# GNN residual-norm kernel: basis products shared between two engines, mask-based placement of message halves, and a reworked load and clear prologue

A Trainium2 kernel in raw Bass, reviewed for correctness before it was run.

## The reference

~~~python
import numpy as np
import jax
import jax.numpy as jnp
def _softmax(x, axis=-1):
    return jax.nn.softmax(x, axis=axis)
def _gelu(x):
    return jax.nn.gelu(x, approximate=True)
def _silu(x):
    return jax.nn.silu(x)
def _sigmoid(x):
    return jax.nn.sigmoid(x)
def _layernorm(x, axis=-1, eps=1e-05):
    m = jnp.mean(x, axis=axis, keepdims=True)
    v = jnp.var(x, axis=axis, keepdims=True)
    return (x - m) / jnp.sqrt(v + eps)
def _scatter_add(tgt, idx, src, axis=0):
    return tgt.at[idx].add(src)
def _segment_sum(src, seg, n):
    return jax.ops.segment_sum(src, seg, n)
kernel_name = 'mk_gnn_resnorm_d1_gnn_r32_19520d'
def setup_inputs(seed: int=0):
    np.random.seed(seed)
    _w = jnp.asarray
    def _rec_inputs():
        import jax
        import jax.numpy as jnp
        _gk = jax.random.key(seed)
        x = -0.0008691 + 1 * jax.random.normal(jax.random.fold_in(_gk, 1), (3125, 64), jnp.float32)
        _s = jax.random.randint(jax.random.fold_in(_gk, 2), (25000,), 0, 3125, jnp.int32)
        _d = jax.random.randint(jax.random.fold_in(_gk, 3), (25000,), 0, 3125, jnp.int32)
        _loop = jnp.arange(3125, dtype=jnp.int32)
        src = jnp.concatenate([_s, _d, _loop])
        dst = jnp.concatenate([_d, _s, _loop])
        _o = jnp.argsort(dst, stable=True)
        src = src[_o]
        dst = dst[_o]
        edge_attr_8 = -0.000153872 + 1.00011 * jax.random.normal(jax.random.fold_in(_gk, 12), (53125, 8), jnp.float32)
        return (x, src, dst, edge_attr_8)
    x, src, dst, edge_attr_8 = _rec_inputs()
    def _L0_gnn_setup():
        import jax, jax.numpy as jnp
        import numpy as np
        N_NODES = 625
        N_EDGES = 31250
        C = 64
        H = 64
        N_BASIS = 8
        key = jax.random.key(seed)
        ks = jax.random.split(key, 10)
        def glorot(k, shape):
            fan_in, fan_out = (shape[0], shape[1])
            lim = np.sqrt(6.0 / (fan_in + fan_out)).astype(np.float32)
            return jax.random.uniform(k, shape, jnp.float32, -lim, lim)
        return {'p': jax.random.normal(ks[0], (N_NODES, C), jnp.float32), 'idx_i': jax.random.randint(ks[1], (N_EDGES,), 0, N_NODES), 'idx_j': jax.random.randint(ks[2], (N_EDGES,), 0, N_NODES), 'basis': jax.random.normal(ks[3], (N_EDGES, N_BASIS), jnp.float32), 'pp_W': glorot(ks[4], (C, C)), 'pp_b': jnp.zeros((C,), jnp.float32), 'pi_W1': glorot(ks[5], (2 * C, H)), 'pi_b1': jnp.zeros((H,), jnp.float32), 'pi_W2': glorot(ks[6], (H, H * N_BASIS)), 'ii_W': glorot(ks[7], (H, C)), 'ii_b': jnp.zeros((C,), jnp.float32)}
    _L0_gnn_all = _L0_gnn_setup()
    _L0_gnn_in = {k: v for k, v in _L0_gnn_all.items() if k in ('pp_W', 'pp_b', 'pi_W1', 'pi_b1', 'pi_W2', 'ii_W', 'ii_b')}
    del _L0_gnn_all
    return {'x': x, 'src': src, 'dst': dst, 'edge_attr_8': edge_attr_8, 'L0_gnn_pp_W': _L0_gnn_in['pp_W'], 'L0_gnn_pp_b': _L0_gnn_in['pp_b'], 'L0_gnn_pi_W1': _L0_gnn_in['pi_W1'], 'L0_gnn_pi_b1': _L0_gnn_in['pi_b1'], 'L0_gnn_pi_W2': _L0_gnn_in['pi_W2'], 'L0_gnn_ii_W': _L0_gnn_in['ii_W'], 'L0_gnn_ii_b': _L0_gnn_in['ii_b']}
def reference(x, src, dst, edge_attr_8, L0_gnn_pp_W, L0_gnn_pp_b, L0_gnn_pi_W1, L0_gnn_pi_b1, L0_gnn_pi_W2, L0_gnn_ii_W, L0_gnn_ii_b):
    import jax
    import jax.numpy as jnp
    def _L0_gnn_ref(p, idx_i, idx_j, basis, pp_W, pp_b, pi_W1, pi_b1, pi_W2, ii_W, ii_b):
        import jax, jax.numpy as jnp
        import numpy as np
        N_NODES = 625
        N_EDGES = 31250
        C = 64
        H = 64
        N_BASIS = 8
        p1 = jnp.tanh(p @ pp_W + pp_b)
        pair = jnp.concatenate([p1[idx_i], p1[idx_j]], axis=-1)
        h = pair @ pi_W1 + pi_b1
        h = (h @ pi_W2).reshape(-1, H, N_BASIS)
        i1 = jnp.einsum('ecb,eb->ec', h, basis)
        i2 = jnp.tanh(i1 @ ii_W + ii_b)
        return p.at[idx_i].add(i2)
    x = _layernorm(x + _L0_gnn_ref(x, src, dst, edge_attr_8, L0_gnn_pp_W, L0_gnn_pp_b, L0_gnn_pi_W1, L0_gnn_pi_b1, L0_gnn_pi_W2, L0_gnn_ii_W, L0_gnn_ii_b), axis=-1)
    return x
_drawn_inputs = setup_inputs
def setup_inputs(seed=0):
    import zlib
    import numpy as np
    out = dict(_drawn_inputs(seed))
    spreads = {'L0_gnn_pp_b': (0.0, 0.1), 'L0_gnn_pi_b1': (0.0, 0.1), 'L0_gnn_ii_b': (0.0, 0.1)}
    factors = {}
    for name, (base, spread) in spreads.items():
        noise = np.random.default_rng([zlib.crc32(name.encode()), seed]).standard_normal(out[name].shape)
        drawn = base * np.exp(spread * noise) if base else spread * noise
        out[name] = jnp.asarray(drawn.astype(out[name].dtype))
    for name, factor in factors.items():
        out[name] = (out[name] * factor).astype(out[name].dtype)
    return out
~~~

## The kernel before

This version passed the check below.

~~~python
import concourse.bass as bass
from concourse import mybir
from contextlib import ExitStack
F32 = mybir.dt.float32
F16 = mybir.dt.float16
BF16 = mybir.dt.bfloat16
I32 = mybir.dt.int32
U32 = mybir.dt.uint32
ALU = mybir.AluOpType
ACT = mybir.ActivationFunctionType
AX = mybir.AxisListType
def gnn_residual_norm_kernel(nc, x, src, dst, basis, pp_w, pp_b, pi_w1, pi_b1, pi_w2, ii_w, ii_b, out):
    P = 128
    N, C = x.shape
    E = src.shape[0]
    NB = basis.shape[1]
    H = ii_w.shape[0]
    EPP = E // P
    TAIL = E - P * EPP
    TG = 4
    TA = 4
    TILES = EPP + 1
    GROUPS = TILES // TG
    assert TILES % (2 * TG) == 0 and TAIL <= P and C == H == 64
    HALF = (N + 1) // 2 + 1
    REST = N - HALF
    SB_COLS = HALF // 4
    assert HALF % 4 == 0 and SB_COLS <= 512
    BLK = -(-HALF // P)
    FULL = HALF // BLK
    HTAIL = (HALF - FULL * BLK, REST - FULL * BLK)
    USED = FULL + 1
    assert all(0 < n < BLK for n in HTAIL) and 96 <= FULL < P
    CHUNKS = [(lo, min(lo + 4, BLK)) for lo in range(0, BLK, 4)]
    a_table = nc.dram_tensor("a_table", (N, H), F32, kind="Internal").ap()
    b_table = nc.dram_tensor("b_table", (N, H), F32, kind="Internal").ap()
    ctx = ExitStack()
    with ctx:
        def sb(name, shape, dt=F32):
            return ctx.enter_context(nc.sbuf_tensor(name, shape, dt))
        def sem(name):
            return ctx.enter_context(nc.semaphore(name))
        bank = [ctx.enter_context(nc.psum_tensor(f"bank{i}", [P, 512], F32)) for i in range(8)]
        sums_ps = bank[0:4]
        hv_ps = bank[4:6]
        turn_ps = bank[6:8]
        index = sb("index", [P, 2, TILES], I32)
        basis_sb = sb("basis_sb", [P, TILES, NB])
        x_sb = sb("x_sb", [P, 2, BLK, C])
        w_diag = sb("w_diag", [P, 2, C])
        w1_diag = sb("w1_diag", [P, 2, 2, H])
        b1_row = sb("b1_row", [P, 2, 2, H])
        ppb_col = sb("ppb_col", [P, 1])
        w2_sb = sb("w2_sb", [H, H * NB])
        iiw_sb = sb("iiw_sb", [H, C])
        ident = sb("ident", [P, P])
        node_i = sb("node_i", [P, HALF], I32)
        node_row = sb("node_row", [P, HALF], F16)
        x_pairs = sb("x_pairs", [P, BLK, 2, C])
        x_turned = sb("x_turned", [P, BLK * P])
        p1_turned = sb("p1_turned", [P, BLK * P])
        ab_sb = sb("ab_sb", [P, 2, 2, BLK, H])
        ident16 = sb("ident16", [P, P], F16)
        w2_turned = sb("w2_turned", [H, NB, 2, H])
        v_f = sb("v_f", [P, NB * C])
        v_parts = sb("v_parts", [P, 2, NB * C], F16)
        zeros = sb("zeros", [P, 512], BF16)
        src_f = sb("src_f", [P, TILES])
        upper = sb("upper", [P, TILES])
        place = sb("place", [P, TILES, 3])
        stage = sb("stage", [P, 2, 2, TG], I32)
        rows = sb("rows", [P, 2, 2, TG, H])
        basis_g = sb("basis_g", [P, 2, TG, NB])
        place_g = sb("place_g", [P, 2, TG, 3])
        h_sb = sb("h_sb", [P, 2, TG, H])
        h_parts = sb("h_parts", [P, 2, TG, 2, H], F16)
        h_turned = sb("h_turned", [P, 2, TG, P], F16)
        prod = sb("prod", [P, 2, TG, NB + 1, C])
        z_sb = sb("z_sb", [P, 2, TG, C])
        msg = sb("msg", [P, 2, TG, C])
        split = sb("split", [P, 2, TG, 2, C], F16)
        parts = sb("parts", [P, 2, TG, 2, 2, C], F16)
        onehot = sb("onehot", [P, 2, TG, HALF], F16)
        agg = sb("agg", [P, USED * BLK])
        y = sb("y", [P, 2, BLK, C])
        sq = sb("sq", [P, 2, BLK, C])
        x_sum = sb("x_sum", [P, 2, BLK])
        xc = sb("xc", [P, 2, BLK, C])
        centre = sb("centre", [P, P])
        mean_of = sb("mean_of", [P, P])
        var = sb("var", [P, 2, BLK])
        std = sb("std", [P, 2, BLK])
        rstd = sb("rstd", [P, 2, BLK])
        eps = sb("eps", [P, 1])
        root_eps = sb("root_eps", [P, 1])
        s_index = sem("s_index")
        s_basis = sem("s_basis")
        s_iib = sem("s_iib")
        s_x = sem("s_x")
        s_w = sem("s_w")
        s_w2 = sem("s_w2")
        s_pre = sem("s_pre")
        s_ident = sem("s_ident")
        s_iota = sem("s_iota")
        s_dve = sem("s_dve")
        s_pairs = sem("s_pairs")
        s_xt = sem("s_xt")
        s_xc = sem("s_xc")
        s_p1 = sem("s_p1")
        s_th = sem("s_th")
        s_ab = sem("s_ab")
        s_abc = sem("s_abc")
        s_w2t = sem("s_w2t")
        s_w2c = sem("s_w2c")
        s_v = sem("s_v")
        s_vc = sem("s_vc")
        s_tables = sem("s_tables")
        staged = sem("staged")
        pool_turns = sem("pool_turns")
        gathered = [sem("gathered0"), sem("gathered1")]
        h_added = sem("h_added")
        h_high = sem("h_high")
        h_ready = sem("h_ready")
        h_transposed = sem("h_transposed")
        h_copied = sem("h_copied")
        hv_ready = sem("hv_ready")
        act_products = sem("act_products")
        dve_products = sem("dve_products")
        z_ready = sem("z_ready")
        activated = sem("activated")
        placed = sem("placed")
        rest_ready = sem("rest_ready")
        parts_ready = sem("parts_ready")
        onehot_ready = sem("onehot_ready")
        scattered = sem("scattered")
        sums_done = sem("sums_done")
        agg_ready = sem("agg_ready")
        agg_turned = sem("agg_turned")
        y_ready = sem("y_ready")
        s_centre = sem("s_centre")
        squared = sem("squared")
        y_var = sem("y_var")
        y_std = sem("y_std")
        y_rstd = sem("y_rstd")
        normed = sem("normed")
        stored = sem("stored")
        block = ctx.enter_context(nc.Block())
        def halves(t):
            for h in range(2):
                lo, mid = h * HALF, h * HALF + FULL * BLK
                yield h, t[lo:mid, :].rearrange("(p j) c -> p j c", j=BLK), \
                    t[mid:mid + HTAIL[h], :].rearrange("(o j) c -> o j c", o=1)
        def write_table(eng, table, i):
            for lo, hi in ((0, 4), (4, 8), (8, BLK)):
                eng.wait_ge(s_abc, (hi + 1) // 2)
                for h, whole, last in halves(table):
                    eng.dma_start(whole[:, lo:hi, :], ab_sb[0:FULL, i, h, lo:hi, :]).then_inc(s_tables, 16)
                    if lo == 0:
                        eng.dma_start(last, ab_sb[FULL:USED, i, h, 0:HTAIL[h], :]).then_inc(s_tables, 16)
        N_TABLES = 16 * 16
        @block.sync
        def _(sp):
            sp.wait_ge(s_pre, 1)
            for h, whole, last in halves(x):
                sp.dma_start(x_sb[0:FULL, h, :, :], whole).then_inc(s_x, 16)
                sp.dma_start(x_sb[FULL:USED, h, 0:HTAIL[h], :], last).then_inc(s_x, 16)
            for i, v in enumerate((src, dst)):
                sp.dma_start(index[:, i, 0:EPP], v[0:P * EPP].rearrange("(p t) -> p t", t=EPP)).then_inc(s_index, 16)
                sp.dma_start(index[0:TAIL, i, EPP:TILES], v[P * EPP:E].rearrange("(p t) -> p t", t=1)).then_inc(s_index, 16)
            write_table(sp, a_table, 0)
            sp.dma_start(basis_sb[:, 0:EPP, :], basis[0:P * EPP, :].rearrange("(p t) b -> p t b", t=EPP)).then_inc(s_basis, 16)
            sp.dma_start(basis_sb[0:TAIL, EPP, :], basis[P * EPP:E, :]).then_inc(s_basis, 16)
            for q, (lo, hi) in enumerate(CHUNKS):
                sp.wait_ge(normed, q + 1)
                for h, whole, last in halves(out):
                    sp.dma_start(whole[:, lo:hi, :], y[0:FULL, h, lo:hi, :]).then_inc(stored, 16)
                    if lo == 0:
                        sp.dma_start(last, y[FULL:USED, h, 0:HTAIL[h], :]).then_inc(stored, 16)
            sp.wait_ge(stored, 16 * (2 * len(CHUNKS) + 2))
        @block.gpsimd
        def _(pool):
            pool.memset(ident[:, :], 0.0).then_inc(s_ident, 1)
            pool.wait_ge(s_ident, 1)
            pool.affine_select(out=ident[:, :], in_=ident[:, :], compare_op=ALU.not_equal, fill=1.0,
                               base=0, pattern=[[-1, P]], channel_multiplier=1).then_inc(s_ident, 1)
            pool.iota(node_i[:, :], pattern=[[1, HALF]], base=0, channel_multiplier=0).then_inc(s_iota, 1)
            def gather(g, slot, first):
                pool.wait_ge(staged, g + 1)
                if not first:
                    pool.wait_ge(h_added, g - 1)
                pool.sem_inc(pool_turns, 1)
                for t in range(TG):
                    for i, table in enumerate((a_table, b_table)):
                        pool.indirect_dma_start(
                            rows[:, slot, i, t, :], None, table[:, :],
                            bass.IndirectOffsetOnAxis(stage[:, slot, i, t:t + 1].bitcast(U32), 0)
                        ).then_inc(gathered[slot], 16)
            pool.wait_ge(s_tables, N_TABLES)
            gather(0, 0, True)
            gather(1, 1, True)
            with pool.Fori(1, GROUPS // 2) as i:
                gather(2 * i, 0, False)
                gather(2 * i + 1, 1, False)
        @block.vector
        def _(dve):
            v = nc.vector
            step = [0]
            def chain(inst):
                step[0] += 1
                inst.then_inc(s_dve, 1)
                dve.wait_ge(s_dve, step[0])
            v.memset(x_sb[96:P, :, :, :], 0.0)
            v.memset(w_diag[:, :, :], 0.0)
            v.memset(w1_diag[:, :, :, :], 0.0)
            v.memset(b1_row[:, :, :, :], 0.0)
            v.memset(index[:, :, EPP:TILES], 0)
            v.memset(basis_sb[:, EPP, :], 0.0).then_inc(s_pre, 1)
            v.memset(place[:, EPP:TILES, :], 0.0)
            v.memset(zeros[:, :], 0.0)
            v.memset(eps[:, :], 1e-5)
            v.memset(agg[:, HALF:USED * BLK], 0.0)
            dve.wait_ge(s_x, 16 * 4)
            for lo, hi in CHUNKS:
                v.tensor_copy(x_pairs[:, lo:hi, :, :].rearrange("p j h c -> p h j c"), x_sb[:, :, lo:hi, :]).then_inc(s_pairs, 1)
            dve.wait_ge(s_ident, 2)
            v.tensor_copy(ident16[:, :], ident[:, :])
            def stage_index(g, slot):
                v.tensor_copy(stage[:, slot, :, :], index[:, :, bass.ds(TG * g, TG)]).then_inc(staged, 1)
            dve.wait_ge(s_index, 16 * 4)
            stage_index(0, 0)
            stage_index(1, 1)
            for b in range(4):
                dve.wait_ge(s_xt, b + 1)
                n = min(512, BLK * P - 512 * b)
                v.tensor_copy(x_turned[:, 512 * b:512 * b + n], bank[b][:, 0:n]).then_inc(s_xc, 1)
            dve.wait_ge(s_w, 16 * 11)
            for q in range((BLK + 1) // 2):
                dve.wait_ge(s_ab, q + 1)
                k = min(2, BLK - 2 * q)
                v.tensor_tensor(ab_sb[:, :, :, 2 * q:2 * q + k, :].rearrange("p a h j c -> p (a h) j c"),
                                bank[q][:, 0:k * 256].rearrange("p (j n c) -> p n j c", n=4, c=H),
                                b1_row[:, :, :, :].rearrange("p a h c -> p (a h) c").unsqueeze(2).to_broadcast([P, 4, k, H]),
                                ALU.add).then_inc(s_abc, 1)
            dve.wait_ge(s_w2t, 1)
            v.tensor_copy(w2_turned[:, :, :, :],
                          bank[4][0:H, :].rearrange("j (b k) -> j b k", k=H).unsqueeze(2).to_broadcast([H, NB, 2, H])
                          ).then_inc(s_w2c, 1)
            dve.wait_ge(s_v, 1)
            chain(v.tensor_copy(v_f[:, :], bank[5][:, :]))
            chain(v.tensor_copy(v_parts[:, 0, :], v_f[:, :]))
            v.tensor_tensor(v_parts[:, 1, :], v_f[:, :], v_parts[:, 0, :], ALU.subtract).then_inc(s_vc, 1)
            dve.wait_ge(s_iota, 1)
            v.tensor_copy(node_row[:, :], node_i[:, :])
            chain(v.tensor_copy(src_f[:, :], index[:, 0, :]))
            chain(v.tensor_scalar(upper[:, :], src_f[:, :], float(HALF), None, ALU.is_ge))
            for rows_of, cols in ((slice(0, P), slice(0, EPP)), (slice(0, TAIL), slice(EPP, TILES))):
                v.scalar_tensor_tensor(out=place[rows_of, cols, 0], in0=upper[rows_of, cols], scalar=-float(HALF),
                                       in1=src_f[rows_of, cols], op0=ALU.mult, op1=ALU.add)
                v.tensor_scalar(place[rows_of, cols, 1], upper[rows_of, cols], -1.0, 1.0, ALU.mult, ALU.add)
                last = v.tensor_copy(place[rows_of, cols, 2], upper[rows_of, cols])
            chain(last)
            chain(v.memset(mean_of[:, :], 0.0))
            for h in range(2):
                last = v.memset(mean_of[64 * h:64 * h + 64, C * h:C * h + C], 1.0 / C)
            chain(last)
            v.tensor_tensor(centre[:, :], ident[:, :], mean_of[:, :], ALU.subtract).then_inc(s_centre, 1)
            chain(v.tensor_reduce(x_sum[:, :, :], x_sb[:, :, :, :], axis=AX.X, op=ALU.add))
            chain(v.scalar_tensor_tensor(out=xc[:, :, :, :].rearrange("p h j c -> p (h j) c"),
                                         in0=x_sum[:, :, :].rearrange("p h j -> p (h j)").unsqueeze(2).to_broadcast([P, 2 * BLK, C]),
                                         scalar=-1.0 / C, in1=x_sb[:, :, :, :].rearrange("p h j c -> p (h j) c"),
                                         op0=ALU.mult, op1=ALU.add))
            chain(v.tensor_scalar(xc[:, :, :, :], xc[:, :, :, :], 2.0, None, ALU.mult))
            dve.wait_ge(s_basis, 16 * 2)
            dve.wait_ge(s_iib, 16 * 2 * TG)
            def take_h(g, pair, slot, stage_next):
                dve.wait_ge(gathered[slot], 2 * TG * 16 * (pair + 1))
                if stage_next:
                    stage_index(g + 2, slot)
                v.tensor_tensor(h_sb[:, slot, :, :], rows[:, slot, 0, :, :], rows[:, slot, 1, :, :],
                                ALU.add).then_inc(h_added, 1)
                v.tensor_copy(basis_g[:, slot, :, :], basis_sb[:, bass.ds(TG * g, TG), :])
                dve.wait_ge(h_added, g + 1)
                v.tensor_copy(h_parts[:, slot, :, 0, :], h_sb[:, slot, :, :]).then_inc(h_high, 1)
                dve.wait_ge(h_high, g + 1)
                v.tensor_tensor(h_parts[:, slot, :, 1, :], h_sb[:, slot, :, :], h_parts[:, slot, :, 0, :],
                                ALU.subtract).then_inc(h_ready, 1)
            def sum_products(g, slot):
                if TA < TG:
                    dve.wait_ge(hv_ready, TG * (g + 1))
                for t in range(TA, TG):
                    v.tensor_tensor(prod[:, slot, t, 0:NB, :], hv_ps[t % 2][:, :].rearrange("p (b c) -> p b c", c=C),
                                    basis_g[:, slot, t, :].unsqueeze(2).to_broadcast([P, NB, C]),
                                    ALU.mult).then_inc(dve_products, 1)
                dve.wait_ge(act_products, TA * (g + 1))
                if TA < TG:
                    dve.wait_ge(dve_products, g + 1)
                v.tensor_reduce(z_sb[:, slot, :, :], prod[:, slot, :, :, :].rearrange("p t b c -> p t c b"),
                                axis=AX.X, op=ALU.add).then_inc(z_ready, 1)
            def scatter_operands(g, slot, first):
                v.tensor_copy(place_g[:, slot, :, :], place[:, bass.ds(TG * g, TG), :]).then_inc(placed, 1)
                dve.wait_ge(placed, g + 1)
                if not first:
                    dve.wait_ge(scattered, TG * (g - 1))
                for t in range(TG):
                    v.tensor_scalar(onehot[:, slot, t, :], node_row[:, :], place_g[:, slot, t, 0:1], None,
                                    ALU.is_equal).then_inc(onehot_ready, 1)
                dve.wait_ge(activated, g + 1)
                v.tensor_tensor(split[:, slot, :, 1, :], msg[:, slot, :, :], split[:, slot, :, 0, :],
                                ALU.subtract).then_inc(rest_ready, 1)
                dve.wait_ge(rest_ready, g + 1)
                for part in range(2):
                    last = v.tensor_tensor(parts[:, slot, :, part, :, :],
                                           split[:, slot, :, part, :].unsqueeze(2).to_broadcast([P, TG, 2, C]),
                                           place_g[:, slot, :, 1:3].unsqueeze(3).to_broadcast([P, TG, 2, C]),
                                           ALU.mult)
                last.then_inc(parts_ready, 1)
            take_h(0, 0, 0, True)
            for g in (1, 2, 3):
                take_h(g, g // 2, g % 2, True)
                sum_products(g - 1, 1 - g % 2)
                scatter_operands(g - 1, 1 - g % 2, g < 3)
            with dve.Fori(2, GROUPS // 2 - 1) as i:
                for slot in range(2):
                    take_h(2 * i + slot, i, slot, True)
                    sum_products(2 * i + slot - 1, 1 - slot)
                    scatter_operands(2 * i + slot - 1, 1 - slot, False)
            for g in (GROUPS - 2, GROUPS - 1):
                take_h(g, g // 2, g % 2, False)
                sum_products(g - 1, 1 - g % 2)
                scatter_operands(g - 1, 1 - g % 2, False)
            sum_products(GROUPS - 1, 1)
            scatter_operands(GROUPS - 1, 1, False)
            for b in (0, 2):
                dve.wait_ge(sums_done, b + 1)
                v.tensor_copy(agg[:, b * SB_COLS:(b + 1) * SB_COLS], sums_ps[b][:, 0:SB_COLS]).then_inc(agg_ready, 1)
            for q, (lo, hi) in enumerate(CHUNKS):
                dve.wait_ge(agg_turned, q + 1)
                v.tensor_tensor(y[0:USED, :, lo:hi, :], xc[0:USED, :, lo:hi, :],
                                bank[4 + q][0:USED, 0:(hi - lo) * P].rearrange("p (j h c) -> p h j c", h=2, c=C),
                                ALU.add).then_inc(y_ready, 1)
            for q, (lo, hi) in enumerate(CHUNKS):
                dve.wait_ge(squared, q + 1)
                v.tensor_reduce(var[0:USED, :, lo:hi], sq[0:USED, :, lo:hi, :], axis=AX.X, op=ALU.add).then_inc(y_var, 1)
            for q, (lo, hi) in enumerate(CHUNKS):
                dve.wait_ge(y_std, q + 1)
                v.reciprocal(rstd[0:USED, :, lo:hi], std[0:USED, :, lo:hi]).then_inc(y_rstd, 1)
                dve.wait_ge(y_rstd, q + 1)
                v.tensor_tensor(y[0:USED, :, lo:hi, :], y[0:USED, :, lo:hi, :],
                                rstd[0:USED, :, lo:hi].unsqueeze(3).to_broadcast([USED, 2, hi - lo, C]),
                                ALU.mult).then_inc(normed, 1)
        @block.scalar
        def _(act):
            a = nc.scalar
            act.wait_ge(s_pre, 1)
            for h in range(2):
                part = slice(64 * h, 64 * h + 64)
                act.dma_start(w_diag[part, h, :], pp_w[:, :]).then_inc(s_w, 16)
                for tab in range(2):
                    act.dma_start(w1_diag[part, tab, h, :], pi_w1[tab * C:(tab + 1) * C, :]).then_inc(s_w, 16)
                act.dma_start(ppb_col[part, :], pp_b.rearrange("(p o) -> p o", o=1)).then_inc(s_w, 16)
                act.dma_start(b1_row[:, 0, h, :], pi_b1.rearrange("(o c) -> o c", o=1).to_broadcast([P, H])).then_inc(s_w, 16)
            act.dma_start(iiw_sb[:, :], ii_w[:, :]).then_inc(s_w, 16)
            act.dma_start(w2_sb[:, :], pi_w2[:, :]).then_inc(s_w2, 16)
            act.wait_ge(s_w, 16 * 11)
            for b in range(4):
                act.wait_ge(s_p1, b + 1)
                n = min(512, BLK * P - 512 * b)
                a.activation(p1_turned[:, 512 * b:512 * b + n], bank[4 + b][:, 0:n], ACT.Tanh,
                             bias=ppb_col[:, 0:1]).then_inc(s_th, 1)
            write_table(act, b_table, 1)
            for slot in range(2):
                for t in range(TG):
                    act.dma_start(prod[:, slot, t, NB, :],
                                  ii_b.rearrange("(o c) -> o c", o=1).to_broadcast([P, C])).then_inc(s_iib, 16)
            def copy_h(g, slot):
                act.wait_ge(h_transposed, g + 1)
                a.activation(h_turned[:, slot, :, :], turn_ps[slot][:, 0:TG * P // 2].bitcast(F16).rearrange("p (t e) -> p t e", e=P),
                             ACT.Copy).then_inc(h_copied, 1)
            def products(g, slot, t):
                act.wait_ge(hv_ready, TG * g + t + 1)
                for b in range(NB):
                    last = a.activation(prod[:, slot, t, b, :], hv_ps[t % 2][:, b * C:(b + 1) * C], ACT.Copy,
                                        scale=basis_g[:, slot, t, b:b + 1])
                last.then_inc(act_products, 1)
            def messages(g, slot, first):
                act.wait_ge(z_ready, g + 1)
                if not first:
                    act.wait_ge(parts_ready, g - 1)
                a.activation(msg[:, slot, :, :], z_sb[:, slot, :, :], ACT.Tanh)
                a.activation(split[:, slot, :, 0, :], z_sb[:, slot, :, :], ACT.Tanh).then_inc(activated, 1)
            def group(g, slot, first_messages, back=True):
                copy_h(g, slot)
                for t in range(TA):
                    products(g, slot, t)
                    if t == 0 and back:
                        messages(g - 1, 1 - slot, first_messages)
            group(0, 0, True, back=False)
            for g in (1, 2, 3):
                group(g, g % 2, g < 3)
            with act.Fori(2, GROUPS // 2) as i:
                for slot in range(2):
                    group(2 * i + slot, slot, False)
            messages(GROUPS - 1, 1, False)
            a.activation(root_eps[:, :], eps[:, :], ACT.Sqrt)
            for b in (1, 3):
                act.wait_ge(sums_done, b + 1)
                a.activation(agg[:, b * SB_COLS:(b + 1) * SB_COLS], sums_ps[b][:, 0:SB_COLS], ACT.Copy).then_inc(agg_ready, 1)
            for q, (lo, hi) in enumerate(CHUNKS):
                act.wait_ge(y_ready, q + 1)
                a.activation(sq[0:USED, :, lo:hi, :], y[0:USED, :, lo:hi, :], ACT.Square).then_inc(squared, 1)
            for q, (lo, hi) in enumerate(CHUNKS):
                act.wait_ge(y_var, q + 1)
                a.activation(std[0:USED, :, lo:hi], var[0:USED, :, lo:hi], ACT.Sqrt, bias=eps[0:USED, 0:1],
                             scale=1.0 / C).then_inc(y_std, 1)
        @block.tensor
        def _(pe):
            m = nc.tensor
            pe.wait_ge(s_ident, 2)
            for j in range(BLK):
                if j % 4 == 0:
                    pe.wait_ge(s_pairs, j // 4 + 1)
                last = m.transpose(bank[j // 4][:, (j % 4) * P:(j % 4 + 1) * P],
                                   x_pairs[:, j, :, :].rearrange("p h c -> p (h c)"), ident[:, :])
                if j % 4 == 3 or j == BLK - 1:
                    last.then_inc(s_xt, 1)
            pe.wait_ge(s_w, 16 * 11)
            for b in range(4):
                pe.wait_ge(s_xc, b + 1)
                n = min(512, BLK * P - 512 * b)
                m.matmul(bank[4 + b][:, 0:n], w_diag[:, :, :].rearrange("p h c -> p (h c)"),
                         x_turned[:, 512 * b:512 * b + n], start=True, stop=True).then_inc(s_p1, 1)
            for j in range(BLK):
                pe.wait_ge(s_th, j // 4 + 1)
                last = m.matmul(bank[j // 2][:, (j % 2) * 256:(j % 2 + 1) * 256], p1_turned[:, j * P:(j + 1) * P],
                                w1_diag[:, :, :, :].rearrange("p a h c -> p (a h c)"), start=True, stop=True)
                if j % 2 == 1 or j == BLK - 1:
                    last.then_inc(s_ab, 1)
            pe.wait_ge(s_w2, 16)
            pe.wait_ge(s_abc, (BLK + 1) // 2)
            w2_b = w2_sb[:, :].rearrange("k (j b) -> k b j", b=NB)
            for b in range(NB):
                last = m.transpose(bank[4][0:H, b * H:(b + 1) * H], w2_b[:, b, :], ident[0:H, 0:H])
            last.then_inc(s_w2t, 1)
            pe.wait_ge(s_w2c, 1)
            for b in range(NB):
                last = m.matmul(bank[5][:, b * C:(b + 1) * C], w2_turned[:, b, :, :].rearrange("j d k -> j (d k)"),
                                iiw_sb[:, :], start=True, stop=True)
            last.then_inc(s_v, 1)
            for b in range(4):
                m.matmul(sums_ps[b][:, 0:SB_COLS], zeros[:, 0:P], zeros[:, 0:SB_COLS], start=True, stop=False,
                         skip_group_check=True)
            pe.wait_ge(s_vc, 1)
            def transpose_h(g, slot):
                pe.wait_ge(h_ready, g + 1)
                for t in range(TG):
                    last = m.transpose(turn_ps[slot][:, t * P // 2:(t + 1) * P // 2].bitcast(F16),
                                       h_parts[:, slot, t, :, :].rearrange("p a k -> p (a k)"), ident16[:, :])
                last.then_inc(h_transposed, 1)
            def times_v(g, slot, t, first):
                if t == 0:
                    pe.wait_ge(h_copied, g + 1)
                if TA == TG:
                    if not (first and t < 2):
                        pe.wait_ge(act_products, TG * g + t - 1)
                elif t >= 2:
                    pe.wait_ge(act_products, TA * g + t - 1)
                elif not first and t == 0:
                    pe.wait_ge(act_products, TA * g)
                elif not first:
                    pe.wait_ge(dve_products, g)
                for part in range(2):
                    last = m.matmul(hv_ps[t % 2][:, :], h_turned[:, slot, t, :], v_parts[:, part, :],
                                    start=(part == 0), stop=(part == 1))
                last.then_inc(hv_ready, 1)
            def scatter_tile(g, slot, t, close=False):
                if t == 0:
                    pe.wait_ge(parts_ready, g + 1)
                pe.wait_ge(onehot_ready, TG * g + t + 1)
                for part, b in [(p, b) for b in range(4) for p in range(2)] if close else [(p, b) for p in range(2) for b in range(4)]:
                    last = m.matmul(sums_ps[b][:, 0:SB_COLS],
                                    parts[:, slot, t, part, :, :].rearrange("p h c -> p (h c)"),
                                    onehot[:, slot, t, b * SB_COLS:(b + 1) * SB_COLS],
                                    start=False, stop=close and part == 1, skip_group_check=True)
                    if close and part == 1:
                        last.then_inc(sums_done, 1)
                if not close:
                    last.then_inc(scattered, 1)
            def group(g, slot, first=False, back=True):
                transpose_h(g, slot)
                for t in range(TG):
                    if back and t != 1:
                        scatter_tile(g - 2, slot, max(t - 1, 0))
                    times_v(g, slot, t, first)
                if back:
                    scatter_tile(g - 2, slot, TG - 1)
            for g in range(4):
                group(g, g % 2, first=g == 0, back=g >= 2)
            with pe.Fori(2, GROUPS // 2) as i:
                for slot in range(2):
                    group(2 * i + slot, slot)
            for g in range(GROUPS - 2, GROUPS):
                for t in range(TG):
                    scatter_tile(g, g % 2, t, close=(g, t) == (GROUPS - 1, TG - 1))
            pe.wait_ge(agg_ready, 4)
            pe.wait_ge(z_ready, GROUPS)
            pe.wait_ge(s_centre, 1)
            agg_by_block = agg[:, :].rearrange("p (n j) -> p j n", j=BLK)
            for j in range(BLK):
                last = m.matmul(bank[4 + j // 4][0:USED, (j % 4) * P:(j % 4 + 1) * P], agg_by_block[:, j, :],
                                centre[:, :], start=True, stop=True)
                if j % 4 == 3 or j == BLK - 1:
                    last.then_inc(agg_turned, 1)
_INS = ['x', 'src', 'dst', 'edge_attr_8', 'L0_gnn_pp_W', 'L0_gnn_pp_b', 'L0_gnn_pi_W1', 'L0_gnn_pi_b1',
        'L0_gnn_pi_W2', 'L0_gnn_ii_W', 'L0_gnn_ii_b']
def kernel(**inputs):
    import numpy as _np
    import concourse.bacc as _bacc
    from concourse import mybir as _mybir
    from concourse.bass_utils import run_bass_kernel_spmd as _run
    nc = _bacc.Bacc("TRN2", target_bir_lowering=False, num_devices=1)
    arrays, args = {}, []
    for name in _INS:
        a = _np.ascontiguousarray(inputs[name])
        arrays[f"in_{name}_dram"] = a
        args.append(nc.dram_tensor(f"in_{name}_dram", a.shape, _mybir.dt.from_np(a.dtype), kind="ExternalInput").ap())
    shape = inputs['x'].shape
    args.append(nc.dram_tensor("out_0_dram", tuple(shape), _mybir.dt.float32, kind="ExternalOutput").ap())
    gnn_residual_norm_kernel(nc, *args)
    r = _run(nc, [arrays], core_ids=[0])
    return r.results[0]["out_0_dram"]
~~~

## The change

The change relieves ScalarE in the steady loop by giving the fourth tile of each group's basis products to VectorE (`TA = 3`). It also replaces the 0/1 multiply that routes messages to the lower or upper node half with a 32-bit AND over fp16 pairs, so half as many elements are processed. The prologue starts the x loads before any clear, moves the weight clears to GpSimd, merges small weight loads, writes the tables in two chunks, and spreads `ii_b` from one loaded row by an on-chip copy.

~~~diff
--- before.py
+++ after.py
@@ -17,9 +17,9 @@
     H = ii_w.shape[0]
     EPP = E // P
     TAIL = E - P * EPP
     TG = 4
-    TA = 4
+    TA = 3
     TILES = EPP + 1
     GROUPS = TILES // TG
     assert TILES % (2 * TG) == 0 and TAIL <= P and C == H == 64
     HALF = (N + 1) // 2 + 1
@@ -30,8 +30,10 @@
     FULL = HALF // BLK
     HTAIL = (HALF - FULL * BLK, REST - FULL * BLK)
     USED = FULL + 1
     assert all(0 < n < BLK for n in HTAIL) and 96 <= FULL < P
+    TABLE_CHUNKS = ((0, 6), (6, BLK))
+    assert max(HTAIL) <= 6
     CHUNKS = [(lo, min(lo + 4, BLK)) for lo in range(0, BLK, 4)]
     a_table = nc.dram_tensor("a_table", (N, H), F32, kind="Internal").ap()
     b_table = nc.dram_tensor("b_table", (N, H), F32, kind="Internal").ap()
     ctx = ExitStack()
@@ -51,8 +53,9 @@
         w1_diag = sb("w1_diag", [P, 2, 2, H])
         b1_row = sb("b1_row", [P, 2, 2, H])
         ppb_col = sb("ppb_col", [P, 1])
         w2_sb = sb("w2_sb", [H, H * NB])
+        iib_row = sb("iib_row", [P, C])
         iiw_sb = sb("iiw_sb", [H, C])
         ident = sb("ident", [P, P])
         node_i = sb("node_i", [P, HALF], I32)
         node_row = sb("node_row", [P, HALF], F16)
@@ -66,13 +69,13 @@
         v_parts = sb("v_parts", [P, 2, NB * C], F16)
         zeros = sb("zeros", [P, 512], BF16)
         src_f = sb("src_f", [P, TILES])
         upper = sb("upper", [P, TILES])
-        place = sb("place", [P, TILES, 3])
+        place = sb("place", [P, TILES, 3], I32)
         stage = sb("stage", [P, 2, 2, TG], I32)
         rows = sb("rows", [P, 2, 2, TG, H])
         basis_g = sb("basis_g", [P, 2, TG, NB])
-        place_g = sb("place_g", [P, 2, TG, 3])
+        place_g = sb("place_g", [P, 2, TG, 3], I32)
         h_sb = sb("h_sb", [P, 2, TG, H])
         h_parts = sb("h_parts", [P, 2, TG, 2, H], F16)
         h_turned = sb("h_turned", [P, 2, TG, P], F16)
         prod = sb("prod", [P, 2, TG, NB + 1, C])
@@ -97,10 +100,13 @@
         s_basis = sem("s_basis")
         s_iib = sem("s_iib")
         s_x = sem("s_x")
         s_w = sem("s_w")
+        s_w1 = sem("s_w1")
         s_w2 = sem("s_w2")
         s_pre = sem("s_pre")
+        s_xclear = sem("s_xclear")
+        s_wclear = sem("s_wclear")
         s_ident = sem("s_ident")
         s_iota = sem("s_iota")
         s_dve = sem("s_dve")
         s_pairs = sem("s_pairs")
@@ -144,42 +150,48 @@
         y_rstd = sem("y_rstd")
         normed = sem("normed")
         stored = sem("stored")
         block = ctx.enter_context(nc.Block())
-        def halves(t):
-            for h in range(2):
-                lo, mid = h * HALF, h * HALF + FULL * BLK
-                yield h, t[lo:mid, :].rearrange("(p j) c -> p j c", j=BLK), \
-                    t[mid:mid + HTAIL[h], :].rearrange("(o j) c -> o j c", o=1)
+        def by_partition(t):
+            return [t[h * HALF:h * HALF + FULL * BLK, :].rearrange("(p j) c -> p j c", j=BLK) for h in range(2)]
+        def last_nodes(t, h):
+            lo = h * HALF + FULL * BLK
+            return t[lo:lo + HTAIL[h], :].rearrange("(o j) c -> o j c", o=1)
         def write_table(eng, table, i):
-            for lo, hi in ((0, 4), (4, 8), (8, BLK)):
+            for lo, hi in TABLE_CHUNKS:
                 eng.wait_ge(s_abc, (hi + 1) // 2)
-                for h, whole, last in halves(table):
+                for h, whole in enumerate(by_partition(table)):
                     eng.dma_start(whole[:, lo:hi, :], ab_sb[0:FULL, i, h, lo:hi, :]).then_inc(s_tables, 16)
                     if lo == 0:
-                        eng.dma_start(last, ab_sb[FULL:USED, i, h, 0:HTAIL[h], :]).then_inc(s_tables, 16)
-        N_TABLES = 16 * 16
+                        eng.dma_start(last_nodes(table, h), ab_sb[FULL:USED, i, h, 0:HTAIL[h], :]).then_inc(s_tables, 16)
+        N_TABLES = 16 * 2 * 2 * (len(TABLE_CHUNKS) + 1)
         @block.sync
         def _(sp):
+            for h, whole in enumerate(by_partition(x)):
+                sp.dma_start(x_sb[0:96, h, :, :], whole[0:96, :, :]).then_inc(s_x, 16)
+            sp.wait_ge(s_xclear, 1)
+            for h, whole in enumerate(by_partition(x)):
+                sp.dma_start(x_sb[96:FULL, h, :, :], whole[96:FULL, :, :]).then_inc(s_x, 16)
+                sp.dma_start(x_sb[FULL:USED, h, 0:HTAIL[h], :], last_nodes(x, h)).then_inc(s_x, 16)
             sp.wait_ge(s_pre, 1)
-            for h, whole, last in halves(x):
-                sp.dma_start(x_sb[0:FULL, h, :, :], whole).then_inc(s_x, 16)
-                sp.dma_start(x_sb[FULL:USED, h, 0:HTAIL[h], :], last).then_inc(s_x, 16)
             for i, v in enumerate((src, dst)):
                 sp.dma_start(index[:, i, 0:EPP], v[0:P * EPP].rearrange("(p t) -> p t", t=EPP)).then_inc(s_index, 16)
                 sp.dma_start(index[0:TAIL, i, EPP:TILES], v[P * EPP:E].rearrange("(p t) -> p t", t=1)).then_inc(s_index, 16)
             write_table(sp, a_table, 0)
             sp.dma_start(basis_sb[:, 0:EPP, :], basis[0:P * EPP, :].rearrange("(p t) b -> p t b", t=EPP)).then_inc(s_basis, 16)
             sp.dma_start(basis_sb[0:TAIL, EPP, :], basis[P * EPP:E, :]).then_inc(s_basis, 16)
             for q, (lo, hi) in enumerate(CHUNKS):
                 sp.wait_ge(normed, q + 1)
-                for h, whole, last in halves(out):
+                for h, whole in enumerate(by_partition(out)):
                     sp.dma_start(whole[:, lo:hi, :], y[0:FULL, h, lo:hi, :]).then_inc(stored, 16)
                     if lo == 0:
-                        sp.dma_start(last, y[FULL:USED, h, 0:HTAIL[h], :]).then_inc(stored, 16)
+                        sp.dma_start(last_nodes(out, h), y[FULL:USED, h, 0:HTAIL[h], :]).then_inc(stored, 16)
             sp.wait_ge(stored, 16 * (2 * len(CHUNKS) + 2))
         @block.gpsimd
         def _(pool):
+            pool.memset(w_diag[:, :, :], 0.0)
+            pool.memset(w1_diag[:, :, :, :], 0.0)
+            pool.memset(b1_row[:, :, :, :], 0.0).then_inc(s_wclear, 1)
             pool.memset(ident[:, :], 0.0).then_inc(s_ident, 1)
             pool.wait_ge(s_ident, 1)
             pool.affine_select(out=ident[:, :], in_=ident[:, :], compare_op=ALU.not_equal, fill=1.0,
                                base=0, pattern=[[-1, P]], channel_multiplier=1).then_inc(s_ident, 1)
@@ -208,19 +220,16 @@
             def chain(inst):
                 step[0] += 1
                 inst.then_inc(s_dve, 1)
                 dve.wait_ge(s_dve, step[0])
-            v.memset(x_sb[96:P, :, :, :], 0.0)
-            v.memset(w_diag[:, :, :], 0.0)
-            v.memset(w1_diag[:, :, :, :], 0.0)
-            v.memset(b1_row[:, :, :, :], 0.0)
+            v.memset(x_sb[96:P, :, :, :], 0.0).then_inc(s_xclear, 1)
             v.memset(index[:, :, EPP:TILES], 0)
             v.memset(basis_sb[:, EPP, :], 0.0).then_inc(s_pre, 1)
-            v.memset(place[:, EPP:TILES, :], 0.0)
+            v.memset(place[:, EPP:TILES, :], 0)
             v.memset(zeros[:, :], 0.0)
             v.memset(eps[:, :], 1e-5)
             v.memset(agg[:, HALF:USED * BLK], 0.0)
-            dve.wait_ge(s_x, 16 * 4)
+            dve.wait_ge(s_x, 16 * 6)
             for lo, hi in CHUNKS:
                 v.tensor_copy(x_pairs[:, lo:hi, :, :].rearrange("p j h c -> p h j c"), x_sb[:, :, lo:hi, :]).then_inc(s_pairs, 1)
             dve.wait_ge(s_ident, 2)
             v.tensor_copy(ident16[:, :], ident[:, :])
@@ -232,9 +241,9 @@
             for b in range(4):
                 dve.wait_ge(s_xt, b + 1)
                 n = min(512, BLK * P - 512 * b)
                 v.tensor_copy(x_turned[:, 512 * b:512 * b + n], bank[b][:, 0:n]).then_inc(s_xc, 1)
-            dve.wait_ge(s_w, 16 * 11)
+            dve.wait_ge(s_w1, 16 * 3)
             for q in range((BLK + 1) // 2):
                 dve.wait_ge(s_ab, q + 1)
                 k = min(2, BLK - 2 * q)
                 v.tensor_tensor(ab_sb[:, :, :, 2 * q:2 * q + k, :].rearrange("p a h j c -> p (a h) j c"),
@@ -253,12 +262,12 @@
             v.tensor_copy(node_row[:, :], node_i[:, :])
             chain(v.tensor_copy(src_f[:, :], index[:, 0, :]))
             chain(v.tensor_scalar(upper[:, :], src_f[:, :], float(HALF), None, ALU.is_ge))
             for rows_of, cols in ((slice(0, P), slice(0, EPP)), (slice(0, TAIL), slice(EPP, TILES))):
-                v.scalar_tensor_tensor(out=place[rows_of, cols, 0], in0=upper[rows_of, cols], scalar=-float(HALF),
+                v.scalar_tensor_tensor(out=place[rows_of, cols, 0].bitcast(F32), in0=upper[rows_of, cols], scalar=-float(HALF),
                                        in1=src_f[rows_of, cols], op0=ALU.mult, op1=ALU.add)
-                v.tensor_scalar(place[rows_of, cols, 1], upper[rows_of, cols], -1.0, 1.0, ALU.mult, ALU.add)
-                last = v.tensor_copy(place[rows_of, cols, 2], upper[rows_of, cols])
+                v.tensor_scalar(place[rows_of, cols, 1], upper[rows_of, cols], -1.0, None, ALU.add)
+                last = v.tensor_scalar(place[rows_of, cols, 2], upper[rows_of, cols], -1.0, None, ALU.mult)
             chain(last)
             chain(v.memset(mean_of[:, :], 0.0))
             for h in range(2):
                 last = v.memset(mean_of[64 * h:64 * h + 64, C * h:C * h + C], 1.0 / C)
@@ -270,9 +279,11 @@
                                          scalar=-1.0 / C, in1=x_sb[:, :, :, :].rearrange("p h j c -> p (h j) c"),
                                          op0=ALU.mult, op1=ALU.add))
             chain(v.tensor_scalar(xc[:, :, :, :], xc[:, :, :, :], 2.0, None, ALU.mult))
             dve.wait_ge(s_basis, 16 * 2)
-            dve.wait_ge(s_iib, 16 * 2 * TG)
+            dve.wait_ge(s_iib, 16)
+            chain(v.tensor_copy(prod[:, :, :, NB, :].rearrange("p s t c -> p (s t) c"),
+                                iib_row[:, :].unsqueeze(1).to_broadcast([P, 2 * TG, C])))
             def take_h(g, pair, slot, stage_next):
                 dve.wait_ge(gathered[slot], 2 * TG * 16 * (pair + 1))
                 if stage_next:
                     stage_index(g + 2, slot)
@@ -301,19 +312,19 @@
                 dve.wait_ge(placed, g + 1)
                 if not first:
                     dve.wait_ge(scattered, TG * (g - 1))
                 for t in range(TG):
-                    v.tensor_scalar(onehot[:, slot, t, :], node_row[:, :], place_g[:, slot, t, 0:1], None,
+                    v.tensor_scalar(onehot[:, slot, t, :], node_row[:, :], place_g[:, slot, t, 0:1].bitcast(F32), None,
                                     ALU.is_equal).then_inc(onehot_ready, 1)
                 dve.wait_ge(activated, g + 1)
                 v.tensor_tensor(split[:, slot, :, 1, :], msg[:, slot, :, :], split[:, slot, :, 0, :],
                                 ALU.subtract).then_inc(rest_ready, 1)
                 dve.wait_ge(rest_ready, g + 1)
                 for part in range(2):
-                    last = v.tensor_tensor(parts[:, slot, :, part, :, :],
-                                           split[:, slot, :, part, :].unsqueeze(2).to_broadcast([P, TG, 2, C]),
-                                           place_g[:, slot, :, 1:3].unsqueeze(3).to_broadcast([P, TG, 2, C]),
-                                           ALU.mult)
+                    last = v.tensor_tensor(parts[:, slot, :, part, :, :].bitcast(I32),
+                                           split[:, slot, :, part, :].bitcast(I32).unsqueeze(2).to_broadcast([P, TG, 2, C // 2]),
+                                           place_g[:, slot, :, 1:3].unsqueeze(3).to_broadcast([P, TG, 2, C // 2]),
+                                           ALU.bitwise_and)
                 last.then_inc(parts_ready, 1)
             take_h(0, 0, 0, True)
             for g in (1, 2, 3):
                 take_h(g, g // 2, g % 2, True)
@@ -350,29 +361,26 @@
                                 ALU.mult).then_inc(normed, 1)
         @block.scalar
         def _(act):
             a = nc.scalar
-            act.wait_ge(s_pre, 1)
+            act.wait_ge(s_wclear, 1)
             for h in range(2):
                 part = slice(64 * h, 64 * h + 64)
                 act.dma_start(w_diag[part, h, :], pp_w[:, :]).then_inc(s_w, 16)
-                for tab in range(2):
-                    act.dma_start(w1_diag[part, tab, h, :], pi_w1[tab * C:(tab + 1) * C, :]).then_inc(s_w, 16)
                 act.dma_start(ppb_col[part, :], pp_b.rearrange("(p o) -> p o", o=1)).then_inc(s_w, 16)
-                act.dma_start(b1_row[:, 0, h, :], pi_b1.rearrange("(o c) -> o c", o=1).to_broadcast([P, H])).then_inc(s_w, 16)
-            act.dma_start(iiw_sb[:, :], ii_w[:, :]).then_inc(s_w, 16)
-            act.dma_start(w2_sb[:, :], pi_w2[:, :]).then_inc(s_w2, 16)
-            act.wait_ge(s_w, 16 * 11)
+            for h in range(2):
+                act.dma_start(w1_diag[64 * h:64 * h + 64, :, h, :], pi_w1.rearrange("(a k) c -> k a c", a=2)).then_inc(s_w1, 16)
+            act.dma_start(b1_row[:, 0, :, :], pi_b1.rearrange("(o h c) -> o h c", o=1, h=1).to_broadcast([P, 2, H])).then_inc(s_w1, 16)
+            act.wait_ge(s_w, 16 * 4)
             for b in range(4):
                 act.wait_ge(s_p1, b + 1)
                 n = min(512, BLK * P - 512 * b)
                 a.activation(p1_turned[:, 512 * b:512 * b + n], bank[4 + b][:, 0:n], ACT.Tanh,
                              bias=ppb_col[:, 0:1]).then_inc(s_th, 1)
+            act.dma_start(iiw_sb[:, :], ii_w[:, :]).then_inc(s_w2, 16)
+            act.dma_start(w2_sb[:, :], pi_w2[:, :]).then_inc(s_w2, 16)
             write_table(act, b_table, 1)
-            for slot in range(2):
-                for t in range(TG):
-                    act.dma_start(prod[:, slot, t, NB, :],
-                                  ii_b.rearrange("(o c) -> o c", o=1).to_broadcast([P, C])).then_inc(s_iib, 16)
+            act.dma_start(iib_row[:, :], ii_b.rearrange("(o c) -> o c", o=1).to_broadcast([P, C])).then_inc(s_iib, 16)
             def copy_h(g, slot):
                 act.wait_ge(h_transposed, g + 1)
                 a.activation(h_turned[:, slot, :, :], turn_ps[slot][:, 0:TG * P // 2].bitcast(F16).rearrange("p (t e) -> p t e", e=P),
                              ACT.Copy).then_inc(h_copied, 1)
@@ -422,21 +430,22 @@
                 last = m.transpose(bank[j // 4][:, (j % 4) * P:(j % 4 + 1) * P],
                                    x_pairs[:, j, :, :].rearrange("p h c -> p (h c)"), ident[:, :])
                 if j % 4 == 3 or j == BLK - 1:
                     last.then_inc(s_xt, 1)
-            pe.wait_ge(s_w, 16 * 11)
+            pe.wait_ge(s_w, 16 * 4)
             for b in range(4):
                 pe.wait_ge(s_xc, b + 1)
                 n = min(512, BLK * P - 512 * b)
                 m.matmul(bank[4 + b][:, 0:n], w_diag[:, :, :].rearrange("p h c -> p (h c)"),
                          x_turned[:, 512 * b:512 * b + n], start=True, stop=True).then_inc(s_p1, 1)
+            pe.wait_ge(s_w1, 16 * 3)
             for j in range(BLK):
                 pe.wait_ge(s_th, j // 4 + 1)
                 last = m.matmul(bank[j // 2][:, (j % 2) * 256:(j % 2 + 1) * 256], p1_turned[:, j * P:(j + 1) * P],
                                 w1_diag[:, :, :, :].rearrange("p a h c -> p (a h c)"), start=True, stop=True)
                 if j % 2 == 1 or j == BLK - 1:
                     last.then_inc(s_ab, 1)
-            pe.wait_ge(s_w2, 16)
+            pe.wait_ge(s_w2, 16 * 2)
             pe.wait_ge(s_abc, (BLK + 1) // 2)
             w2_b = w2_sb[:, :].rearrange("k (j b) -> k b j", b=NB)
             for b in range(NB):
                 last = m.transpose(bank[4][0:H, b * H:(b + 1) * H], w2_b[:, b, :], ident[0:H, 0:H])
~~~

## The check

The check is the build for the chip, then a run in the instruction-level simulator with its race detector on. The run must end, and the outputs must be finite and agree with the reference within bounds. The ways it can end:

A. it passes
B. a data race: two accesses to the same memory (SBUF, PSUM or DRAM) that nothing orders, a PSUM bank conflict among them
C. a semaphore race: a wait that different increments can meet, or an increment or clear that is not ordered with a wait and can change what the wait sees
D. deadlock or hang: instructions wait on each other for ever, whether the build finds the cycle, the simulator stops, or the run times out
E. NaN or inf turns up in an output or on the way
F. wrong values: finite, but they differ from the reference by more than the check allows
G. a read of memory that was never written or still holds another tile's data, or an access out of bounds
H. the build refuses the kernel: no space, an operand or instruction that the hardware rules do not allow, or a check of the builder such as low-precision accumulation
I. the chip stops the program with an error

## The review, before the run

Sizes: EPP=415, TAIL=5, TILES=416, GROUPS=104, HALF=1564, BLK=13, FULL=120, HTAIL=(4,1), USED=121.

**Product split, banks 4 and 5.** With `TA = 3`, ScalarE reads t=0,1,2 (banks 4,5,4) and VectorE reads t=3 (bank 5).
- t=2 waits for `act_products` 3g+1, so tile 0 has been read. t=3 waits for 3g+2, so tile 1 has been read.
- t=0 of the next group waits for 3g, so the previous t=2 has been read.
- t=1 waits for `dve_products` g. One increment per group makes that exactly the previous t=3.
- VectorE reads only after `hv_ready` reaches 4(g+1).
- Before banks 4 to 7 are reused at the end, `pe.wait_ge(z_ready, GROUPS)` covers both readers.

**Reuse that relied on ScalarE seeing t=3.** ScalarE no longer waits for the fourth `hv_ready`.
- `h_turned[slot]` is rewritten in `copy_h(g)` after `h_transposed` g+1. PE issues that increment after `times_v(g-2, 3)`, so the rewrite is safe.
- `basis_g[slot]` and `h_parts[slot]` are rewritten in `take_h(g)`. By then `sum_products(g-2)` has waited for `hv_ready` and for `act_products` 3(g-1).
- VectorE's own read of `basis_g` follows the `h_high` wait, whose increment comes from a later VectorE instruction.
- The reduce waits for `dve_products` g+1, so it sees VectorE's products.

**Deadlock.** `times_v(g,1)` needs `sum_products(g-1)`. That needs `take_h(g)` and all four tiles of g-1, none of which needs `times_v(g,1)`. `scatter_operands(g-1)` needs `messages(g-1)`, which of group g's `times_v` steps needs only `times_v(g,0)`. Groups 0 to 3 and the last two close the same way.

**Semaphore totals.**
- `s_x` gets 2+4 DMAs and the wait is 96.
- `s_w` gets 4 and waits for 64. `s_w1` gets 3 and waits for 48. `s_w2` gets 2 and waits for 32. `s_iib` gets 1.
- `s_tables` gets 6 per table, 12×16=192, which equals `N_TABLES`.
- Table chunks wait for `s_abc` 3 and 7, covering blocks 0–5 and 0–12. HTAIL of 4 fits the first chunk.

**Clears against loads.**
- x rows 0–95 are disjoint from the memset of 96–127. Later rows wait for `s_xclear`.
- The weight loads wait for `s_wclear`, carried by the last of three GpSimd memsets. Each memset covers all partitions and each core takes them in order, so the last completion implies the earlier two. PE and VectorE inherit this order through `s_w` and `s_w1`.
- `iiw_sb` is now under `s_w2`, which PE waits for before using it.
- The `prod` bias row is filled under `chain` before the loop, and nothing else writes that row.

**Masks.** `upper - 1` and `-upper` give -1 or 0, which are exact in int32; -0.0 converts to 0. The tail rows stay 0, so their parts are zero.

**The int32 copy of column 0.** This place deserves the least trust. `place` is int32 and column 0 carries fp32 bits, while `place_g` is filled by a VectorE `tensor_copy`. The Trainium skill's VectorE page says integer operands are converted to fp32 and are exact only below 2^24. The stored floats are integers up to 1563, which need at most 10 fraction bits, so the low 13 bits of each pattern are zero. The pattern then has at most 17 significant bits and survives the conversion exactly. -1 survives too.

**The AND.** All three operands are int32. The Trainium skill's page on DVE scalar operands and raw-bit mode says AND is exact on the 32-bit lane. `split` and `parts` have even offsets and strides, so the 2-to-4-byte `bitcast` divides evenly. The shapes agree at [P, 4, 2, 32].

**Shapes of the new DMAs.** `w1_diag[..., :, h, :]` and the rearranged `pi_w1` are both [64, 2, 64]. The bias broadcast is [128, 2, 64]. Loop wait values now use multiples of 3, and `place` already used a stride of 3 with a loop offset.

The remaining risk is a builder rule on `bitcast` or int32 outputs, or the race detector not crediting the earlier GpSimd memsets.

A 83%, B 4%, C 1%, D 2%, E 1%, F 3%, G 1%, H 4%, I 1%.

Forecast: A

## The result

The version passed the check.

## Which parts matter

Each of these was run through the same check:

- the change without its part at lines 305 to 364 (from `v.tensor_scalar(onehot[:, slot, t, :], node_row[:, :], place_g[:, slot`) of the kernel before: failed with a data race ("RaceCondition: Single-core race (core 0) / WRITE(w_diag) without proper synchronization with prior op WRITE(w_diag) which is Pool instruction #5, but this WRITE is only synchronized with Pool instructions through #4. The current op is SDMA packets on HWDGE queue of Activation (qActDynamicHW) engines 0,1,2,3,4,5,6,7,8,9,10,11,12,13,14,15 (#0 on engine 0). / Prior Instruction I-91 :  PL Memset out=[dt.float32@w_diag_set:[[128, 128], [1, 128]]] mode=Const constant=0 ")

## Why

The run decides the outcome. The reasons below come from the code, except where the one left-out run speaks.

**Weight clears on GpSimd.** `w_diag`, `w1_diag` and `b1_row` are now cleared by GpSimd and then partly overwritten by loads issued from ScalarE's queue. The order is `pool.memset(b1_row[:, :, :, :], 0.0).then_inc(s_wclear, 1)` followed by `act.wait_ge(s_wclear, 1)`.

The left-out run stopped at this link. The omitted lines include the start of the ScalarE prologue, so `act.wait_ge(s_pre, 1)` returned while the clears stayed on GpSimd. `s_pre` is raised by VectorE, which no longer performs those clears. The detector stopped on "WRITE(w_diag) without proper synchronization with prior op WRITE(w_diag) which is Pool instruction #5, but this WRITE is only synchronized with Pool instructions through #4".

In the full version the increment sits on the third memset, and the detector accepted it for the two before it. A clear moved to another engine without its wait was enough to fail.

**Hidden second break in that run.** The omitted lines also hold every `then_inc(s_w1, 16)`, while PE and VectorE still wait on `s_w1`. They also hold the AND, while the masks would remain 0 and -1 for a multiply. The run stopped before either could show, so it says nothing about them.

**Banks 4 and 5.** With `TA = 3`, tile 3 is read from bank 5 by VectorE. PE guards the next write to that bank with `pe.wait_ge(dve_products, g)`, and one increment per group makes the count exact. For tiles 2 and 3 it waits for `TA * g + t - 1`, that is 3g+1 and 3g+2, so tiles 0 and 1 have been read. For tile 0 it waits for 3g, so the previous tile 2 has been read. Guarding tile 1 with `act_products` instead would leave VectorE's read of bank 5 unordered (not run).

**Reuse of `prod`.** ScalarE writes `prod[slot]` for group g after its own `messages(g-2)`, which waited for `z_ready` g-1. That is the reduce which read the slot.

**Node positions inside an int32 tensor.** `place` holds fp32 bits in column 0, written through `.bitcast(F32)`, and `place_g` is filled by an int32 `tensor_copy`. By the Trainium skill's VectorE page, integers pass through fp32 and are exact only below 2^24, which most of these patterns exceed in value. Positions are whole numbers from 0 to 1563, so bits 12 to 0 of each pattern are zero. What remains spans bits 30 to 13, at most 18 bits, so a conversion to fp32 loses nothing. Arbitrary fp32 values in that column could lose low bits if the copy converts (not run).

**The AND.** The masks come from `upper - 1` and `-upper`, so each is 0 or -1. An int32 mask covers two fp16 values, and the innermost 64 becomes `C // 2` on both inputs and in the output view. Masks left at 0 and 1 would keep only the lowest bit of each pair (not run).

**Loads and totals.** `x_sb` partitions 0–95 need no clear. Loads of later partitions wait for `s_xclear`, and six DMAs meet `16 * 6`. `s_w` has four loads, `s_w1` three and `s_w2` two. The tables have twelve transfers, 192 in all, equal to `N_TABLES`.

**Not settled.** The pass does not show whether the simulator's int32 copy converts or moves bits, since these values survive both. No change was tested alone: the left-out run dropped several lines together and stopped at the missing `s_wclear` wait.

## On a chip

The Trainium skill's GPSIMD page says consecutive Pool instructions are not a barrier between the cores, so taking one increment on the third memset as covering the first two rests on each core finishing its share of one before starting the next; no chip run shows this. The fp32 conversion that the VectorE page describes would not harm the int32 copy, by the bit count above. No timing was shown for either version.

## The review in hindsight

The forecast was right. The step that decided it was tracing each moved or split access to the wait that replaced the old one, in particular "The weight loads wait for `s_wclear`, carried by the last of three GpSimd memsets." The left-out run confirms that this link is necessary, and the pass confirms that the detector credits the earlier memsets, which the review had kept as a remaining risk.

The bank 4 and 5 counts were worked with real numbers and closed the largest loop change.

There is one small slip. The review says "The pattern then has at most 17 significant bits". For 1563 the pattern runs from bit 30 to bit 13, which is 18 bits. That is still below 24, so the conclusion stands.

## What to carry to other kernels

When a clear moves to another engine, move the wait of every DMA that later writes the same buffer: in the left-out run the old wait named a semaphore raised by the wrong engine, and the detector reported a write-after-write race. When part of a bank's readers move to another engine, recount each PE wait tile by tile against the engine that now reads that bank. When float bits travel through an integer copy on VectorE and the copy may convert to fp32, count the significant bits of the pattern against the 2^24 limit in the Trainium skill.
